# A change to a kernel

A Trainium2 kernel in raw Bass. Each change is traced through the code before it is run; then its result is given, and at the end why.

## The kernel

This version passes the check below.

~~~python
import concourse.bass as bass
from concourse import mybir
from contextlib import ExitStack
import numpy as np
N_TABLES = 26
N_MATRIX = 8
def lookup_order(sizes):
    smallest = sorted(range(len(sizes)), key=lambda f: (sizes[f], f))[:N_MATRIX]
    return [f for f in range(len(sizes)) if f not in smallest] + sorted(smallest)
def pair_rows(first_row, order):
    vector = [0] + [1 + f for f in order]
    n_vec = len(vector)
    rows, cols = np.triu_indices(n_vec, k=1)
    place = np.zeros((n_vec, n_vec), dtype=np.int64)
    place[rows, cols] = np.arange(len(rows))
    place[cols, rows] = np.arange(len(rows))
    return np.array([first_row + place[vector[n], vector[(n + k) % n_vec]]
                     for n in range(n_vec) for k in range(1, n_vec // 2 + 1)])
def dlrm_tower(nc, dense, ids_gather, ids_matrix, gather_tables, matrix_tables,
               w1_dense, w1_pairs, w1_again, b1, w2, b2, w3, y):
    fp32 = mybir.dt.float32
    fp32r = mybir.dt.float32r
    ALU = mybir.AluOpType
    ACT = mybir.ActivationFunctionType
    P = 128
    B, D = dense.shape
    NGT = len(gather_tables)
    NMT = len(matrix_tables)
    NT_ = 1 + NGT
    NV = NT_ + NMT
    PITCH = 32
    KD = NV // 2
    NC = 3
    KP = NV * KD // NC
    Q = 32
    NQ = P // Q
    U = 2
    UB = U * P
    TURNS = B // UB
    G4 = 4
    NG = -(-NT_ // G4)
    MG = -(-NMT // 2)
    KV = 125
    CV = [t.shape[0] // KV for t in matrix_tables]
    RING = 3
    EARLY = RING
    H1 = w1_dense.shape[1]
    H2 = w2.shape[1]
    C1, C2 = H1 // P, H2 // P
    assert all(t.shape[0] % KV == 0 for t in matrix_tables)
    groups = [list(range(g * G4, min(NT_, (g + 1) * G4))) for g in range(NG)]
    gathers = [len([v for v in g if v > 0]) for g in groups]
    ctx = ExitStack()
    with ctx:
        def sb(name, shape, dt=fp32):
            return ctx.enter_context(nc.sbuf_tensor(name, shape, dt))
        def pb(name, shape):
            return ctx.enter_context(nc.psum_tensor(name, shape, fp32))
        def sem(name):
            return ctx.enter_context(nc.semaphore(name))
        index = [sb(f"index{u}", [P, NGT], mybir.dt.int32) for u in range(U)]
        rows = [sb(f"rows{u}", [P, NT_ * D]) for u in range(U)]
        vecs = [sb(f"vecs{u}", [D, P, NV]) for u in range(U)]
        ids_early = sb("ids_early", [KV, EARLY, UB], mybir.dt.int32)
        ids_late = sb("ids_late", [KV, NMT - EARLY, UB], mybir.dt.int32)
        row_no = sb("row_no", [KV, 1], mybir.dt.int32)
        row_nof = sb("row_nof", [KV, 1])
        select = [sb(f"select{i}", [KV, max(CV[i::RING]), UB], fp32r) for i in range(RING)]
        staged = sb("staged", [P, 2 * max(CV) * D])
        table_raw = [staged[0:KV, i * max(CV) * D:(i + 1) * max(CV) * D].rearrange("p (c d) -> p c d", d=D)
                     for i in range(2)]
        table_hi = [sb(f"table_hi{m}", [KV, CV[m], D], fp32r) for m in range(NMT)]
        table_lo = [sb(f"table_lo{m}", [KV, CV[m], D], fp32r) for m in range(NMT)]
        GRAM = (NV + KD) * PITCH
        gram_b = sb("gram_b", [P, U * GRAM])
        assert C1 * UB + C2 * UB + U * NV * KD <= 2 * max(CV) * D
        h1_t = staged[:, 0:C1 * UB].rearrange("p (c b) -> p c b", b=UB)
        h2_t = staged[:, C1 * UB:(C1 + C2) * UB].rearrange("p (c b) -> p c b", b=UB)
        pairs_b = [staged[:, (C1 + C2) * UB + u * NV * KD:(C1 + C2) * UB + (u + 1) * NV * KD]
                   for u in range(U)]
        pairs_hi = sb("pairs_hi", [KP, NC, UB], fp32r)
        pairs_lo = sb("pairs_lo", [KP, NC, UB], fp32r)
        dense_hi = sb("dense_hi", [D, UB], fp32r)
        dense_lo = sb("dense_lo", [D, UB], fp32r)
        h1_hi = sb("h1_hi", [P, C1, UB], fp32r)
        h1_lo = sb("h1_lo", [P, C1, UB], fp32r)
        y_row = sb("y_row", [1, UB])
        ident = sb("ident", [P, P])
        w1d = sb("w1d", [D, H1])
        w1e = sb("w1e", [D, H1])
        assert NC * H1 + C1 * H2 <= U * GRAM
        w1p = gram_b[0:KP, 0:NC * H1].rearrange("p (c n) -> p c n", n=H1)
        w2s = gram_b[:, NC * H1:NC * H1 + C1 * H2].rearrange("p (c n) -> p c n", n=H2)
        w1s_hi = sb("w1s_hi", [D, H1], fp32r)
        w1s_lo = sb("w1s_lo", [D, H1], fp32r)
        w1p_hi = sb("w1p_hi", [KP, NC, H1], fp32r)
        w1p_lo = sb("w1p_lo", [KP, NC, H1], fp32r)
        w2_hi = sb("w2_hi", [P, C1, H2], fp32r)
        w2_lo = sb("w2_lo", [P, C1, H2], fp32r)
        w3s = sb("w3s", [P, C2])
        b1s = sb("b1s", [P, C1])
        b2s = sb("b2s", [P, C2])
        vec_ps = [pb(f"vec_ps{i}", [P, 512]) for i in range(2)]
        gram_ps = pb("gram_ps", [P, Q * PITCH])
        pair_ps = pb("pair_ps", [P, 512])
        h1_ps = pb("h1_ps", [P, C1, UB])
        h2_ps = pb("h2_ps", [P, C2, UB])
        index_in = [sem(f"index_in{u}") for u in range(U)]
        dense_in = [sem(f"dense_in{u}") for u in range(U)]
        early_in = sem("early_in")
        late_in = sem("late_in")
        table_in = [sem(f"table_in{i}") for i in range(2)]
        gathered = [[sem(f"gathered{u}_{g}") for g in range(NG)] for u in range(U)]
        tiles_begun = sem("tiles_begun")
        weights_in = sem("weights_in")
        ident_zero = sem("ident_zero")
        ident_ready = sem("ident_ready")
        row_no_made = sem("row_no_made")
        row_no_ready = sem("row_no_ready")
        hi_ready = sem("hi_ready")
        lo_ready = sem("lo_ready")
        w1_summed = sem("w1_summed")
        weights_hi = sem("weights_hi")
        weights_lo = sem("weights_lo")
        ids_ahead = sem("ids_ahead")
        gram_cleared = sem("gram_cleared")
        selected = sem("selected")
        looked_up = sem("looked_up")
        looked_kept = sem("looked_kept")
        vec_made = sem("vec_made")
        kept_act = sem("kept_act")
        kept_dve = sem("kept_dve")
        gram_made = sem("gram_made")
        gram_kept = sem("gram_kept")
        pairs_picked = sem("pairs_picked")
        pairs_made = sem("pairs_made")
        pairs_high = sem("pairs_high")
        pairs_low = sem("pairs_low")
        dense_high = sem("dense_high")
        dense_low = sem("dense_low")
        h1_made = sem("h1_made")
        h1_kept = sem("h1_kept")
        h1_high = sem("h1_high")
        h1_low = sem("h1_low")
        h2_made = sem("h2_made")
        h2_kept = sem("h2_kept")
        y_made = sem("y_made")
        y_kept = sem("y_kept")
        y_out = sem("y_out")
        FILLS = MG + U * NG
        def fill_of(u, g):
            return MG + u * NG + g
        def by_act(u, g):
            return fill_of(u, g) % 2 == 0
        def groups_kept(engine_is_act, upto):
            return len([f for f in range(MG, upto + 1) if (f % 2 == 0) == engine_is_act])
        PER_ACT = groups_kept(True, FILLS - 1)
        PER_DVE = groups_kept(False, FILLS - 1)
        def wait_bank(pe, turn, fill, first):
            last = fill - 2
            if last < 0:
                if first:
                    return
                last = max(f for f in range(FILLS) if f % 2 == fill % 2)
                if last % 2 == 0:
                    pe.wait_ge(kept_act, turn * PER_ACT)
                else:
                    pe.wait_ge(kept_dve, turn * PER_DVE)
            elif last < MG:
                pe.wait_ge(looked_kept, turn * MG + (last + 1))
            elif last % 2 == 0:
                pe.wait_ge(kept_act, turn * PER_ACT + groups_kept(True, last))
            else:
                pe.wait_ge(kept_dve, turn * PER_DVE + groups_kept(False, last))
        block = ctx.enter_context(nc.Block())
        ids_g = ids_gather.rearrange("(t p) f -> t p f", p=P)
        dense_rows = dense.rearrange("(t p) d -> t p d", p=P)
        y_rows = y.rearrange("(t b) o -> t o b", b=UB)
        ROUNDS = TURNS - 1 + U
        ALL = slice(0, UB)
        TILE = [slice(u * P, (u + 1) * P) for u in range(U)]
        ids_m = ids_matrix.rearrange("f (t b) -> t f b", b=UB)
        def on_all(turn, lo, hi):
            return ids_m[turn, lo:hi, :].rearrange("f (o b) -> o f b", o=1).broadcast_to([KV, hi - lo, UB])
        @block.sync
        def _(sp):
            for u in range(U):
                sp.dma_start(index[u][:, :], ids_g[u, :, :]).then_inc(index_in[u], 16)
            sp.dma_start(ids_early[:, :, :], on_all(0, 0, EARLY)).then_inc(early_in, 16)
            for m in range(NMT):
                if m >= 2:
                    sp.wait_ge(lo_ready, m - 1)
                sp.dma_start(table_raw[m % 2][:, 0:CV[m], :],
                             matrix_tables[m].rearrange("(c k) d -> k c d", k=KV)).then_inc(table_in[m % 2], 16)
                if m == 1:
                    sp.dma_start(ids_late[:, :, :], on_all(0, EARLY, NMT)).then_inc(late_in, 16)
                    for u in range(U):
                        sp.dma_start(rows[u][:, 0:D], dense_rows[u, :, :]).then_inc(dense_in[u], 16)
            with sp.Fori(1, TURNS) as i:
                sp.wait_ge(selected, (i - 1) * NMT + EARLY)
                sp.dma_start(ids_early[:, :, :], on_all(i, 0, EARLY)).then_inc(early_in, 16)
                sp.wait_ge(selected, i * NMT)
                sp.dma_start(ids_late[:, :, :], on_all(i, EARLY, NMT)).then_inc(late_in, 16)
                for u in range(U):
                    sp.wait_ge(vec_made, (i * U + (u - U + 1)) * NG)
                    sp.dma_start(index[u][:, :], ids_g[i * U + u, :, :]).then_inc(index_in[u], 16)
                    sp.dma_start(rows[u][:, 0:D], dense_rows[i * U + u, :, :]).then_inc(dense_in[u], 16)
        @block.gpsimd
        def _(pool):
            nc.gpsimd.iota(row_no[:, :], pattern=[[0, 1]], base=0, channel_multiplier=1).then_inc(row_no_made, 1)
            nc.gpsimd.memset(ident[:, :], 0.0).then_inc(ident_zero, 1)
            pool.wait_ge(ident_zero, 1)
            nc.gpsimd.affine_select(out=ident[:, :], in_=ident[:, :], compare_op=ALU.not_equal, fill=1.0, base=0,
                                    pattern=[[-1, P]], channel_multiplier=1).then_inc(ident_ready, 1)
            def gather_tile(turn, u, first):
                if not first:
                    pool.wait_ge(vec_made, (turn * U + (u - U + 1)) * NG)
                pool.wait_ge(index_in[u], (turn + 1) * 16)
                pool.sem_inc(tiles_begun, 1)
                for g in range(NG):
                    for v in groups[g]:
                        if v > 0:
                            nc.gpsimd.indirect_dma_start(
                                out=rows[u][:, v * D:(v + 1) * D], out_offset=None, in_=gather_tables[v - 1][:, :],
                                in_offset=bass.IndirectOffsetOnAxis(ap=index[u][:, v - 1:v], axis=0),
                            ).then_inc(gathered[u][g], 16)
            for u in range(U):
                gather_tile(0, u, True)
            with pool.Fori(1, TURNS) as i:
                for u in range(U):
                    gather_tile(i, u, False)
        @block.tensor
        def _(pe):
            def look_up(turn, group, first):
                wait_bank(pe, turn, group, first)
                for m in range(2 * group, min(2 * group + 2, NMT)):
                    if first:
                        pe.wait_ge(hi_ready, m + 1)
                        pe.wait_ge(lo_ready, m + 1)
                    pe.wait_ge(selected, turn * NMT + (m + 1))
                    out = vec_ps[group % 2][:, (m % 2) * UB:(m % 2 + 1) * UB]
                    for c in range(CV[m]):
                        nc.tensor.matmul(out, table_hi[m][:, c, :], select[m % RING][:, c, :], start=c == 0, stop=False)
                        last = nc.tensor.matmul(out, table_lo[m][:, c, :], select[m % RING][:, c, :], start=False,
                                                stop=c == CV[m] - 1)
                    last.then_inc(looked_up, 1)
            def tile_vectors(turn, u, first):
                for g in range(NG):
                    if g == 0:
                        pe.wait_ge(dense_in[u], (turn + 1) * 16)
                    pe.wait_ge(gathered[u][g], (turn + 1) * (16 * gathers[g]))
                    fill = fill_of(u, g)
                    wait_bank(pe, turn, fill, first)
                    for k, v in enumerate(groups[g]):
                        last = nc.tensor.transpose(vec_ps[fill % 2][:, k * P:(k + 1) * P],
                                                   rows[u][:, v * D:(v + 1) * D], ident[:, :])
                    last.then_inc(vec_made, 1)
            def tile_gram(turn, u, first):
                pe.wait_ge(kept_act, turn * PER_ACT + groups_kept(True, fill_of(u, NG - 1)))
                pe.wait_ge(kept_dve, turn * PER_DVE + groups_kept(False, fill_of(u, NG - 1)))
                pe.wait_ge(looked_kept, (turn + 1) * MG)
                if not (first and u == 0):
                    pe.wait_ge(gram_kept, turn * U + u)
                for j in range(Q):
                    for q in range(NQ):
                        mine = vecs[u][:, q * Q + j, :]
                        last = nc.tensor.matmul(gram_ps[q * Q:q * Q + NV, j * PITCH:j * PITCH + NV], mine, mine,
                                                start=True, stop=True)
                last.then_inc(gram_made, 1)
            def tile_pairs(turn, u, first):
                pe.wait_ge(pairs_picked, turn * U + (u + 1))
                if not (first and u == 0):
                    pe.wait_ge(pairs_high, turn * U + u)
                    pe.wait_ge(pairs_low, turn * U + u)
                for c in range(NC):
                    last = nc.tensor.transpose(pair_ps[0:KP, c * P:(c + 1) * P], pairs_b[u][:, c * KP:(c + 1) * KP],
                                               ident[:, :])
                last.then_inc(pairs_made, 1)
            def products(out, w_hi, w_lo, x_hi, x_lo, start, stop):
                nc.tensor.matmul(out, w_hi, x_lo, start=start, stop=False)
                nc.tensor.matmul(out, w_lo, x_hi, start=False, stop=False)
                return nc.tensor.matmul(out, w_hi, x_hi, start=False, stop=stop)
            def layer1(rnd, cols, tiles, first):
                for part in (pairs_high, pairs_low, dense_high, dense_low):
                    pe.wait_ge(part, tiles)
                if not first:
                    pe.wait_ge(h1_kept, rnd * C1)
                for o in range(C1):
                    out, rows_o = h1_ps[:, o, cols], slice(o * P, (o + 1) * P)
                    products(out, w1s_hi[:, rows_o], w1s_lo[:, rows_o], dense_hi[:, cols], dense_lo[:, cols], True, False)
                    for c in range(NC):
                        last = products(out, w1p_hi[:, c, rows_o], w1p_lo[:, c, rows_o], pairs_hi[:, c, cols],
                                        pairs_lo[:, c, cols], False, c == NC - 1)
                    last.then_inc(h1_made, 1)
            def layer2(rnd, cols, first):
                if not first:
                    pe.wait_ge(y_kept, rnd)
                pe.wait_ge(h1_high, (rnd + 1) * (C1 // 2))
                pe.wait_ge(h1_low, (rnd + 1) * (C1 // 2))
                for o in range(C2):
                    rows_o = slice(o * P, (o + 1) * P)
                    for c in range(C1):
                        last = products(h2_ps[:, o, cols], w2_hi[:, c, rows_o], w2_lo[:, c, rows_o], h1_hi[:, c, cols],
                                        h1_lo[:, c, cols], c == 0, c == C1 - 1)
                    last.then_inc(h2_made, 1)
            def layer3(rnd, cols):
                pe.wait_ge(h2_kept, (rnd + 1) * C2)
                for c in range(C2):
                    last = nc.tensor.matmul(h2_ps[0:1, 0, cols], w3s[:, c:c + 1], h2_t[:, c, cols], start=c == 0,
                                            stop=c == C2 - 1)
                last.then_inc(y_made, 1)
            def turn_all(turn, before, first, second, last=False):
                for group in range(MG):
                    look_up(turn, group, first)
                    if group == 1 and not first:
                        tile_pairs(before, U - 1, False)
                tile_vectors(turn, 0, first)
                if not first:
                    layer1(before, ALL, before * U + U, second)
                tile_gram(turn, 0, first)
                if not first:
                    layer2(before, ALL, second)
                if last:
                    tile_pairs(turn, 0, first)
                    layer3(before, ALL)
                    layer1(turn, TILE[0], turn * U + 1, False)
                    layer2(turn, TILE[0], False)
                    layer3(turn, TILE[0])
                    tile_vectors(turn, 1, first)
                else:
                    tile_vectors(turn, 1, first)
                    tile_pairs(turn, 0, first)
                    if not first:
                        layer3(before, ALL)
                tile_gram(turn, 1, first)
            pe.wait_ge(ident_ready, 1)
            pe.wait_ge(gram_cleared, 1)
            turn_all(0, None, True, False)
            pe.wait_ge(weights_hi, 3)
            pe.wait_ge(weights_lo, 3)
            turn_all(1, 0, False, True)
            with pe.Fori(2, TURNS - 1) as i:
                turn_all(i, i - 1, False, False)
            turn_all(TURNS - 1, TURNS - 2, False, False, last=True)
            tile_pairs(TURNS - 1, U - 1, False)
            layer1(ROUNDS - 1, TILE[1], TURNS * U, False)
            layer2(ROUNDS - 1, TILE[1], False)
            layer3(ROUNDS - 1, TILE[1])
        @block.scalar
        def _(act):
            act.dma_start(w1d[:, :], w1_dense[:, :]).then_inc(weights_in, 16)
            act.dma_start(w1e[:, :], w1_again[:, :]).then_inc(weights_in, 16)
            act.dma_start(w1p, w1_pairs.rearrange("(c k) n -> k c n", k=KP)).then_inc(weights_in, 16)
            act.dma_start(w2s, w2.rearrange("(c k) n -> k c n", k=P)).then_inc(weights_in, 16)
            with nc.allow_non_contiguous_dma(reason="small columns, once"):
                act.dma_start(w3s[:, :], w3.rearrange("(c k) o -> k (c o)", k=P)).then_inc(weights_in, 16)
                act.dma_start(b1s[:, :], b1.rearrange("(c k) -> k c", k=P)).then_inc(weights_in, 16)
                act.dma_start(b2s[:, :], b2.rearrange("(c k) -> k c", k=P)).then_inc(weights_in, 16)
            for m in range(NMT):
                act.wait_ge(table_in[m % 2], (m // 2 + 1) * 16)
                nc.scalar.copy(table_hi[m][:, :, :], table_raw[m % 2][:, 0:CV[m], :]).then_inc(hi_ready, 1)
            def keep_looked_up(turn, group, first):
                n = min(2, NMT - 2 * group)
                act.wait_ge(looked_up, turn * NMT + (2 * group + n))
                if group == 0 and not first:
                    act.wait_ge(gram_made, turn * U)
                at = NT_ + 2 * group
                for u in range(U):
                    src = vec_ps[group % 2][:, 0:n * UB].rearrange("p (m u b) -> p u b m", u=U, b=P)
                    last = nc.scalar.copy(vecs[u][:, :, at:at + n], src[:, u])
                last.then_inc(looked_kept, 1)
            def keep_pairs(turn, u):
                act.wait_ge(pairs_made, turn * U + (u + 1))
                nc.scalar.copy(pairs_hi[:, :, TILE[u]],
                               pair_ps[0:KP, 0:NC * P].rearrange("p (c b) -> p c b", b=P)).then_inc(pairs_high, 1)
            def keep_vectors(turn, u):
                for g in range(NG):
                    bank = vec_ps[fill_of(u, g) % 2]
                    if not by_act(u, g):
                        continue
                    act.wait_ge(vec_made, turn * (U * NG) + (u * NG + g + 1))
                    n = len(groups[g])
                    nc.scalar.copy(vecs[u][:, :, g * G4:g * G4 + n],
                                   bank[:, 0:n * P].rearrange("p (v b) -> p b v", b=P)).then_inc(kept_act, 1)
            def keep_dense(turn, u):
                act.wait_ge(kept_act, turn * PER_ACT + groups_kept(True, fill_of(u, NG - 1)))
                act.wait_ge(kept_dve, turn * PER_DVE + groups_kept(False, fill_of(u, NG - 1)))
                nc.scalar.copy(dense_hi[:, TILE[u]], vecs[u][:, :, 0]).then_inc(dense_high, 1)
            def relu1(rnd, cols, first):
                if not first:
                    act.wait_ge(h2_made, rnd * C2)
                for o in range(C1):
                    act.wait_ge(h1_made, rnd * C1 + (o // 2 * 2 + 2))
                    nc.scalar.activation(h1_t[:, o, cols], h1_ps[:, o, cols], ACT.Relu,
                                         bias=b1s[:, o:o + 1]).then_inc(h1_kept, 1)
                    if o % 2:
                        act.wait_ge(h1_kept, rnd * C1 + (o + 1))
                        nc.scalar.copy(h1_hi[:, o - 1:o + 1, cols], h1_t[:, o - 1:o + 1, cols]).then_inc(h1_high, 1)
            def relu2(rnd, cols, first):
                if not first:
                    act.wait_ge(y_made, rnd)
                act.wait_ge(h2_made, (rnd + 1) * C2)
                for o in range(C2):
                    nc.scalar.activation(h2_t[:, o, cols], h2_ps[:, o, cols], ACT.Relu,
                                         bias=b2s[:, o:o + 1]).then_inc(h2_kept, 1)
            def give_y(turn, rnd, cols, first):
                act.wait_ge(y_made, rnd + 1)
                if not first:
                    act.wait_ge(y_out, rnd * 16)
                nc.scalar.copy(y_row[:, cols], h2_ps[0:1, 0, cols]).then_inc(y_kept, 1)
                act.wait_ge(y_kept, rnd + 1)
                act.dma_start(y_rows[turn, :, cols], y_row[:, cols]).then_inc(y_out, 16)
            def turn_all(turn, before, first, second, last=False):
                for group in range(MG):
                    keep_looked_up(turn, group, first)
                    if group == 1 and not first:
                        keep_pairs(before, U - 1)
                if first:
                    act.wait_ge(weights_in, 7 * 16)
                    nc.scalar.copy(w1p_hi[:, :, :], w1p).then_inc(weights_hi, 1)
                    nc.scalar.copy(w2_hi[:, :, :], w2s).then_inc(weights_hi, 1)
                    act.wait_ge(w1_summed, 1)
                    nc.scalar.copy(w1s_hi[:, :], w1d[:, :]).then_inc(weights_hi, 1)
                keep_vectors(turn, 0)
                if not first:
                    relu1(before, ALL, second)
                keep_dense(turn, 0)
                if not first:
                    relu2(before, ALL, second)
                if last:
                    keep_pairs(turn, 0)
                    give_y(before, before, ALL, second)
                    relu1(turn, TILE[0], False)
                    relu2(turn, TILE[0], False)
                    give_y(turn, turn, TILE[0], False)
                    keep_vectors(turn, 1)
                    keep_dense(turn, 1)
                else:
                    keep_vectors(turn, 1)
                    keep_dense(turn, 1)
                    keep_pairs(turn, 0)
                    if not first:
                        give_y(before, before, ALL, second)
            turn_all(0, None, True, False)
            turn_all(1, 0, False, True)
            with act.Fori(2, TURNS - 1) as i:
                turn_all(i, i - 1, False, False)
            turn_all(TURNS - 1, TURNS - 2, False, False, last=True)
            keep_pairs(TURNS - 1, U - 1)
            relu1(ROUNDS - 1, TILE[1], False)
            relu2(ROUNDS - 1, TILE[1], False)
            give_y(TURNS - 1, ROUNDS - 1, TILE[1], False)
            act.wait_ge(y_out, ROUNDS * 16)
        @block.vector
        def _(dve):
            nc.vector.memset(gram_ps[:, :], 0.0).then_inc(gram_cleared, 1)
            dve.wait_ge(row_no_made, 1)
            nc.vector.tensor_copy(row_nof[:, :], row_no[:, :]).then_inc(row_no_ready, 1)
            def split_table(m):
                dve.wait_ge(hi_ready, m + 1)
                nc.vector.tensor_tensor(table_lo[m][:, :, :], table_raw[m % 2][:, 0:CV[m], :],
                                        table_hi[m][:, :, :].bitcast(fp32), ALU.subtract).then_inc(lo_ready, 1)
            def make_ahead(turn, late):
                half = ids_late if late else ids_early
                dve.wait_ge(late_in if late else early_in, (turn + 1) * 16)
                nc.vector.tensor_scalar(half[:, :, :], half[:, :, :], row_nof[:, 0:1],
                                        None, ALU.subtract).then_inc(ids_ahead, 1)
            def make_selection(turn, m, first):
                if m in (0, EARLY):
                    late = int(m == EARLY)
                    make_ahead(turn, late)
                    dve.wait_ge(ids_ahead, turn * 2 + (late + 1))
                if m >= RING:
                    dve.wait_ge(looked_up, turn * NMT + (m - RING + 1))
                elif not first:
                    last_user = max(n for n in range(NMT) if n % RING == m % RING)
                    dve.wait_ge(looked_up, turn * NMT + (last_user + 1 - NMT))
                ids = ids_early[:, m, :] if m < EARLY else ids_late[:, m - EARLY, :]
                for c in range(CV[m]):
                    last = nc.vector.tensor_scalar(select[m % RING][:, c, :], ids, float(c * KV), None, ALU.is_equal)
                last.then_inc(selected, 1)
            def lower_pairs(turn, u):
                dve.wait_ge(pairs_high, turn * U + (u + 1))
                nc.vector.tensor_tensor(pairs_lo[:, :, TILE[u]], pair_ps[0:KP, 0:NC * P].rearrange("p (c b) -> p c b", b=P),
                                        pairs_hi[:, :, TILE[u]].bitcast(fp32), ALU.subtract).then_inc(pairs_low, 1)
            def lower_dense(turn, u):
                dve.wait_ge(dense_high, turn * U + (u + 1))
                nc.vector.tensor_tensor(dense_lo[:, TILE[u]], vecs[u][:, :, 0], dense_hi[:, TILE[u]].bitcast(fp32),
                                        ALU.subtract).then_inc(dense_low, 1)
            def lower_h1(rnd, cols):
                for bank in range(C1 // 2):
                    two = slice(2 * bank, 2 * bank + 2)
                    dve.wait_ge(h1_high, rnd * (C1 // 2) + (bank + 1))
                    nc.vector.tensor_tensor(h1_lo[:, two, cols], h1_t[:, two, cols], h1_hi[:, two, cols].bitcast(fp32),
                                            ALU.subtract).then_inc(h1_low, 1)
            def split_weights():
                dve.wait_ge(weights_in, 7 * 16)
                nc.vector.tensor_tensor(w1d[:, :], w1d[:, :], w1e[:, :], ALU.add).then_inc(w1_summed, 1)
                for n, (lo, hi, w) in enumerate(((w1p_lo[:, :, :], w1p_hi[:, :, :], w1p), (w2_lo[:, :, :], w2_hi[:, :, :], w2s),
                                                 (w1s_lo[:, :], w1s_hi[:, :], w1d[:, :]))):
                    dve.wait_ge(weights_hi, n + 1)
                    nc.vector.tensor_tensor(lo, w, hi.bitcast(fp32), ALU.subtract).then_inc(weights_lo, 1)
            def keep_vectors(turn, u, first):
                for g in range(NG):
                    if by_act(u, g):
                        continue
                    dve.wait_ge(vec_made, turn * (U * NG) + (u * NG + g + 1))
                    n = len(groups[g])
                    nc.vector.tensor_copy(vecs[u][:, :, g * G4:g * G4 + n],
                                          vec_ps[fill_of(u, g) % 2][:, 0:n * P].rearrange("p (v b) -> p b v", b=P)
                                          ).then_inc(kept_dve, 1)
            def turn_products(turn, u, first):
                dve.wait_ge(gram_made, turn * U + (u + 1))
                if not first:
                    dve.wait_ge(pairs_made, turn * U + (u - U + 1))
                src = gram_ps[:, :].rearrange("p (j m) -> p m j", m=PITCH)
                nc.vector.transpose(gram_b[:, u * GRAM:u * GRAM + NV * PITCH], src[:, 0:NV, :])
                nc.vector.transpose(gram_b[:, u * GRAM + NV * PITCH:(u + 1) * GRAM], src[:, 0:KD, :]).then_inc(gram_kept, 1)
                dve.wait_ge(gram_kept, turn * U + (u + 1))
                picked = bass.AP(gram_b, u * GRAM + PITCH, [[U * GRAM, P], [PITCH + 1, NV], [PITCH, KD]])
                nc.vector.tensor_copy(pairs_b[u].rearrange("p (n k) -> p n k", k=KD),
                                      picked).then_inc(pairs_picked, 1)
            def turn_all(turn, before, first, second, last):
                for m in range(EARLY, NMT):
                    if first:
                        split_table(m)
                    make_selection(turn, m, first)
                if first:
                    split_weights()
                else:
                    lower_pairs(before, U - 1)
                keep_vectors(turn, 0, first)
                if not last:
                    for m in range(2):
                        make_selection(turn + 1, m, False)
                if not first:
                    lower_h1(before, ALL)
                lower_dense(turn, 0)
                if not last:
                    make_selection(turn + 1, EARLY - 1, False)
                turn_products(turn, 0, first)
                if last:
                    lower_pairs(turn, 0)
                    lower_h1(turn, TILE[0])
                    keep_vectors(turn, 1, first)
                    lower_dense(turn, 1)
                else:
                    keep_vectors(turn, 1, first)
                    lower_dense(turn, 1)
                    lower_pairs(turn, 0)
                turn_products(turn, 1, first)
            dve.wait_ge(row_no_ready, 1)
            for m in range(EARLY):
                split_table(m)
                make_selection(0, m, True)
            turn_all(0, None, True, False, False)
            with dve.Fori(1, TURNS - 1) as i:
                turn_all(i, i - 1, False, False, False)
            turn_all(TURNS - 1, TURNS - 2, False, False, True)
            lower_pairs(TURNS - 1, U - 1)
            lower_h1(ROUNDS - 1, TILE[1])
def kernel(r_dense_proj, ids, W_top1, b_top1, W_top2, b_top2, W_top3, **tables):
    import concourse.bacc as bacc
    from concourse.bass_utils import run_bass_kernel_spmd
    nc = bacc.Bacc("TRN2", target_bir_lowering=False, num_devices=1, dynamic_dma_scratch_size=8192)
    arrays = {}
    def given(name, a):
        a = np.ascontiguousarray(a)
        arrays[name] = a
        return nc.dram_tensor(name, a.shape, mybir.dt.from_np(a.dtype), kind="ExternalInput").ap()
    D = r_dense_proj.shape[1]
    W = np.asarray(W_top1)
    ids = np.asarray(ids)
    order = lookup_order([tables[f"tbl_{f}"].shape[0] for f in range(N_TABLES)])
    gather, matrix = order[:-N_MATRIX], order[-N_MATRIX:]
    args = [
        given("dense", r_dense_proj), given("ids_gather", ids[:, gather]), given("ids_matrix", ids[:, matrix].T),
        [given(f"tbl_{f}", tables[f"tbl_{f}"]) for f in gather],
        [given(f"tbl_{f}", tables[f"tbl_{f}"]) for f in matrix],
        given("w1_dense", W[0:D]), given("w1_pairs", W[pair_rows(D, order)]), given("w1_again", W[W.shape[0] - D:]),
        given("b1", b_top1), given("w2", W_top2), given("b2", b_top2), given("w3", W_top3),
    ]
    y = nc.dram_tensor("y", (r_dense_proj.shape[0], W_top3.shape[1]), mybir.dt.float32, kind="ExternalOutput").ap()
    dlrm_tower(nc, *args, y)
    r = run_bass_kernel_spmd(nc, [arrays], core_ids=[0])
    return r.results[0]["y"]
~~~

## The check

Each version is built for the chip and then run in the instruction-level simulator with its race detector on. The run must end, and the outputs must be finite and agree with the reference within bounds. A version can fail by a data race, a semaphore race, a deadlock, NaN or inf, wrong values, a read of memory that it has not written, or a refusal by the build. The simulator fills memory that was never written with NaN and refuses most reads of bytes that still belong to an earlier tile.

## Change 1, to the kernel above

~~~diff
--- before.py
+++ after.py
@@ -6,7 +6,7 @@
 N_MATRIX = 8
 def lookup_order(sizes):
     smallest = sorted(range(len(sizes)), key=lambda f: (sizes[f], f))[:N_MATRIX]
-    return [f for f in range(len(sizes)) if f not in smallest] + sorted(smallest)
+    return [f for f in range(len(sizes)) if f not in smallest] + smallest
 def pair_rows(first_row, order):
     vector = [0] + [1 + f for f in order]
     n_vec = len(vector)
@@ -100,9 +100,9 @@
         w3s = sb("w3s", [P, C2])
         b1s = sb("b1s", [P, C1])
         b2s = sb("b2s", [P, C2])
-        vec_ps = [pb(f"vec_ps{i}", [P, 512]) for i in range(2)]
+        vec_ps = [pb(f"vec_ps{i}", [P, 512]) for i in range(3)]
         gram_ps = pb("gram_ps", [P, Q * PITCH])
-        pair_ps = pb("pair_ps", [P, 512])
+        pair_ps = vec_ps[2]
         h1_ps = pb("h1_ps", [P, C1, UB])
         h2_ps = pb("h2_ps", [P, C2, UB])
         index_in = [sem(f"index_in{u}") for u in range(U)]
@@ -147,31 +147,42 @@
         y_made = sem("y_made")
         y_kept = sem("y_kept")
         y_out = sem("y_out")
-        FILLS = MG + U * NG
-        def fill_of(u, g):
-            return MG + u * NG + g
-        def by_act(u, g):
-            return fill_of(u, g) % 2 == 0
-        def groups_kept(engine_is_act, upto):
-            return len([f for f in range(MG, upto + 1) if (f % 2 == 0) == engine_is_act])
-        PER_ACT = groups_kept(True, FILLS - 1)
-        PER_DVE = groups_kept(False, FILLS - 1)
-        def wait_bank(pe, turn, fill, first):
-            last = fill - 2
-            if last < 0:
-                if first:
-                    return
-                last = max(f for f in range(FILLS) if f % 2 == fill % 2)
-                if last % 2 == 0:
-                    pe.wait_ge(kept_act, turn * PER_ACT)
-                else:
-                    pe.wait_ge(kept_dve, turn * PER_DVE)
-            elif last < MG:
-                pe.wait_ge(looked_kept, turn * MG + (last + 1))
-            elif last % 2 == 0:
-                pe.wait_ge(kept_act, turn * PER_ACT + groups_kept(True, last))
+        T_PER_TURN = U * NG
+        LOOKED = [("M", g) for g in range(MG)]
+        LOOKED_FIRST = LOOKED
+        LOOKED_LATER = LOOKED[:2] + [("X", U - 1 - U)] + LOOKED[2:]
+        T_FIRST = [("T", k) for k in range(NG)]
+        T_SECOND = [("T", k) for k in range(NG, T_PER_TURN)]
+        USUAL = LOOKED_LATER + T_FIRST + T_SECOND + [("X", 0)]
+        IN_FIRST_TURN = LOOKED_FIRST + T_FIRST + T_SECOND + [("X", 0)]
+        IN_LAST_TURN = LOOKED_LATER + T_FIRST + [("X", 0)] + T_SECOND + [("X", U - 1)]
+        def bank_of(user):
+            kind, n = user
+            return {"M": n % 2, "T": n % 3, "X": 2}[kind]
+        def by_act(k):
+            return k % 2 == 0
+        def groups_kept(engine_is_act, k):
+            return len([i for i in range(k + 1) if by_act(i) == engine_is_act])
+        PER_ACT = groups_kept(True, T_PER_TURN - 1)
+        PER_DVE = groups_kept(False, T_PER_TURN - 1)
+        def wait_emptied(pe, turn, user, turns_ago):
+            kind, n = user
+            if kind == "M":
+                pe.wait_ge(looked_kept, turn * MG + (n + 1 - turns_ago * MG))
+            elif kind == "X":
+                pe.wait_ge(pairs_high, turn * U + (n + 1 - turns_ago * U))
+                pe.wait_ge(pairs_low, turn * U + (n + 1 - turns_ago * U))
+            elif by_act(n):
+                pe.wait_ge(kept_act, turn * PER_ACT + (groups_kept(True, n) - turns_ago * PER_ACT))
             else:
-                pe.wait_ge(kept_dve, turn * PER_DVE + groups_kept(False, last))
+                pe.wait_ge(kept_dve, turn * PER_DVE + (groups_kept(False, n) - turns_ago * PER_DVE))
+        def wait_bank(pe, turn, user, first, last=False):
+            users = IN_FIRST_TURN if first else IN_LAST_TURN if last else USUAL
+            before = [x for x in users[:users.index(user)] if bank_of(x) == bank_of(user)]
+            if before:
+                wait_emptied(pe, turn, before[-1], 0)
+            elif not first:
+                wait_emptied(pe, turn, [x for x in USUAL if bank_of(x) == bank_of(user)][-1], 1)
         block = ctx.enter_context(nc.Block())
         ids_g = ids_gather.rearrange("(t p) f -> t p f", p=P)
         dense_rows = dense.rearrange("(t p) d -> t p d", p=P)
@@ -232,32 +243,32 @@
         @block.tensor
         def _(pe):
             def look_up(turn, group, first):
-                wait_bank(pe, turn, group, first)
+                wait_bank(pe, turn, ("M", group), first)
                 for m in range(2 * group, min(2 * group + 2, NMT)):
                     if first:
                         pe.wait_ge(hi_ready, m + 1)
                         pe.wait_ge(lo_ready, m + 1)
                     pe.wait_ge(selected, turn * NMT + (m + 1))
-                    out = vec_ps[group % 2][:, (m % 2) * UB:(m % 2 + 1) * UB]
+                    out = vec_ps[bank_of(("M", group))][:, (m % 2) * UB:(m % 2 + 1) * UB]
                     for c in range(CV[m]):
                         nc.tensor.matmul(out, table_hi[m][:, c, :], select[m % RING][:, c, :], start=c == 0, stop=False)
                         last = nc.tensor.matmul(out, table_lo[m][:, c, :], select[m % RING][:, c, :], start=False,
                                                 stop=c == CV[m] - 1)
                     last.then_inc(looked_up, 1)
-            def tile_vectors(turn, u, first):
+            def tile_vectors(turn, u, first, last_turn=False):
                 for g in range(NG):
                     if g == 0:
                         pe.wait_ge(dense_in[u], (turn + 1) * 16)
                     pe.wait_ge(gathered[u][g], (turn + 1) * (16 * gathers[g]))
-                    fill = fill_of(u, g)
-                    wait_bank(pe, turn, fill, first)
+                    mine = ("T", u * NG + g)
+                    wait_bank(pe, turn, mine, first, last_turn)
                     for k, v in enumerate(groups[g]):
-                        last = nc.tensor.transpose(vec_ps[fill % 2][:, k * P:(k + 1) * P],
+                        last = nc.tensor.transpose(vec_ps[bank_of(mine)][:, k * P:(k + 1) * P],
                                                    rows[u][:, v * D:(v + 1) * D], ident[:, :])
                     last.then_inc(vec_made, 1)
             def tile_gram(turn, u, first):
-                pe.wait_ge(kept_act, turn * PER_ACT + groups_kept(True, fill_of(u, NG - 1)))
-                pe.wait_ge(kept_dve, turn * PER_DVE + groups_kept(False, fill_of(u, NG - 1)))
+                pe.wait_ge(kept_act, turn * PER_ACT + groups_kept(True, u * NG + NG - 1))
+                pe.wait_ge(kept_dve, turn * PER_DVE + groups_kept(False, u * NG + NG - 1))
                 pe.wait_ge(looked_kept, (turn + 1) * MG)
                 if not (first and u == 0):
                     pe.wait_ge(gram_kept, turn * U + u)
@@ -267,11 +278,10 @@
                         last = nc.tensor.matmul(gram_ps[q * Q:q * Q + NV, j * PITCH:j * PITCH + NV], mine, mine,
                                                 start=True, stop=True)
                 last.then_inc(gram_made, 1)
-            def tile_pairs(turn, u, first):
-                pe.wait_ge(pairs_picked, turn * U + (u + 1))
-                if not (first and u == 0):
-                    pe.wait_ge(pairs_high, turn * U + u)
-                    pe.wait_ge(pairs_low, turn * U + u)
+            def tile_pairs(turn, tile, first, last_turn=False):
+                u = tile % U
+                pe.wait_ge(pairs_picked, turn * U + (tile + 1))
+                wait_bank(pe, turn, ("X", tile), first, last_turn)
                 for c in range(NC):
                     last = nc.tensor.transpose(pair_ps[0:KP, c * P:(c + 1) * P], pairs_b[u][:, c * KP:(c + 1) * KP],
                                                ident[:, :])
@@ -313,7 +323,7 @@
                 for group in range(MG):
                     look_up(turn, group, first)
                     if group == 1 and not first:
-                        tile_pairs(before, U - 1, False)
+                        tile_pairs(turn, -1, False)
                 tile_vectors(turn, 0, first)
                 if not first:
                     layer1(before, ALL, before * U + U, second)
@@ -321,12 +331,12 @@
                 if not first:
                     layer2(before, ALL, second)
                 if last:
-                    tile_pairs(turn, 0, first)
+                    tile_pairs(turn, 0, first, True)
                     layer3(before, ALL)
                     layer1(turn, TILE[0], turn * U + 1, False)
                     layer2(turn, TILE[0], False)
                     layer3(turn, TILE[0])
-                    tile_vectors(turn, 1, first)
+                    tile_vectors(turn, 1, first, True)
                 else:
                     tile_vectors(turn, 1, first)
                     tile_pairs(turn, 0, first)
@@ -342,21 +352,22 @@
             with pe.Fori(2, TURNS - 1) as i:
                 turn_all(i, i - 1, False, False)
             turn_all(TURNS - 1, TURNS - 2, False, False, last=True)
-            tile_pairs(TURNS - 1, U - 1, False)
+            tile_pairs(TURNS - 1, U - 1, False, True)
             layer1(ROUNDS - 1, TILE[1], TURNS * U, False)
             layer2(ROUNDS - 1, TILE[1], False)
             layer3(ROUNDS - 1, TILE[1])
         @block.scalar
         def _(act):
-            act.dma_start(w1d[:, :], w1_dense[:, :]).then_inc(weights_in, 16)
-            act.dma_start(w1e[:, :], w1_again[:, :]).then_inc(weights_in, 16)
-            act.dma_start(w1p, w1_pairs.rearrange("(c k) n -> k c n", k=KP)).then_inc(weights_in, 16)
-            act.dma_start(w2s, w2.rearrange("(c k) n -> k c n", k=P)).then_inc(weights_in, 16)
-            with nc.allow_non_contiguous_dma(reason="small columns, once"):
-                act.dma_start(w3s[:, :], w3.rearrange("(c k) o -> k (c o)", k=P)).then_inc(weights_in, 16)
-                act.dma_start(b1s[:, :], b1.rearrange("(c k) -> k c", k=P)).then_inc(weights_in, 16)
-                act.dma_start(b2s[:, :], b2.rearrange("(c k) -> k c", k=P)).then_inc(weights_in, 16)
-            for m in range(NMT):
+            def load_weights():
+                act.dma_start(w1d[:, :], w1_dense[:, :]).then_inc(weights_in, 16)
+                act.dma_start(w1e[:, :], w1_again[:, :]).then_inc(weights_in, 16)
+                act.dma_start(w1p, w1_pairs.rearrange("(c k) n -> k c n", k=KP)).then_inc(weights_in, 16)
+                act.dma_start(w2s, w2.rearrange("(c k) n -> k c n", k=P)).then_inc(weights_in, 16)
+                with nc.allow_non_contiguous_dma(reason="small columns, once"):
+                    act.dma_start(w3s[:, :], w3.rearrange("(c k) o -> k (c o)", k=P)).then_inc(weights_in, 16)
+                    act.dma_start(b1s[:, :], b1.rearrange("(c k) -> k c", k=P)).then_inc(weights_in, 16)
+                    act.dma_start(b2s[:, :], b2.rearrange("(c k) -> k c", k=P)).then_inc(weights_in, 16)
+            def raise_table(m):
                 act.wait_ge(table_in[m % 2], (m // 2 + 1) * 16)
                 nc.scalar.copy(table_hi[m][:, :, :], table_raw[m % 2][:, 0:CV[m], :]).then_inc(hi_ready, 1)
             def keep_looked_up(turn, group, first):
@@ -366,7 +377,7 @@
                     act.wait_ge(gram_made, turn * U)
                 at = NT_ + 2 * group
                 for u in range(U):
-                    src = vec_ps[group % 2][:, 0:n * UB].rearrange("p (m u b) -> p u b m", u=U, b=P)
+                    src = vec_ps[bank_of(("M", group))][:, 0:n * UB].rearrange("p (m u b) -> p u b m", u=U, b=P)
                     last = nc.scalar.copy(vecs[u][:, :, at:at + n], src[:, u])
                 last.then_inc(looked_kept, 1)
             def keep_pairs(turn, u):
@@ -375,16 +386,17 @@
                                pair_ps[0:KP, 0:NC * P].rearrange("p (c b) -> p c b", b=P)).then_inc(pairs_high, 1)
             def keep_vectors(turn, u):
                 for g in range(NG):
-                    bank = vec_ps[fill_of(u, g) % 2]
-                    if not by_act(u, g):
+                    k = u * NG + g
+                    bank = vec_ps[bank_of(("T", k))]
+                    if not by_act(k):
                         continue
                     act.wait_ge(vec_made, turn * (U * NG) + (u * NG + g + 1))
                     n = len(groups[g])
                     nc.scalar.copy(vecs[u][:, :, g * G4:g * G4 + n],
                                    bank[:, 0:n * P].rearrange("p (v b) -> p b v", b=P)).then_inc(kept_act, 1)
             def keep_dense(turn, u):
-                act.wait_ge(kept_act, turn * PER_ACT + groups_kept(True, fill_of(u, NG - 1)))
-                act.wait_ge(kept_dve, turn * PER_DVE + groups_kept(False, fill_of(u, NG - 1)))
+                act.wait_ge(kept_act, turn * PER_ACT + groups_kept(True, u * NG + NG - 1))
+                act.wait_ge(kept_dve, turn * PER_DVE + groups_kept(False, u * NG + NG - 1))
                 nc.scalar.copy(dense_hi[:, TILE[u]], vecs[u][:, :, 0]).then_inc(dense_high, 1)
             def relu1(rnd, cols, first):
                 if not first:
@@ -412,15 +424,12 @@
                 act.dma_start(y_rows[turn, :, cols], y_row[:, cols]).then_inc(y_out, 16)
             def turn_all(turn, before, first, second, last=False):
                 for group in range(MG):
+                    if first:
+                        for m in range(2 * group + 2, min(2 * group + 4, NMT)):
+                            raise_table(m)
                     keep_looked_up(turn, group, first)
                     if group == 1 and not first:
                         keep_pairs(before, U - 1)
-                if first:
-                    act.wait_ge(weights_in, 7 * 16)
-                    nc.scalar.copy(w1p_hi[:, :, :], w1p).then_inc(weights_hi, 1)
-                    nc.scalar.copy(w2_hi[:, :, :], w2s).then_inc(weights_hi, 1)
-                    act.wait_ge(w1_summed, 1)
-                    nc.scalar.copy(w1s_hi[:, :], w1d[:, :]).then_inc(weights_hi, 1)
                 keep_vectors(turn, 0)
                 if not first:
                     relu1(before, ALL, second)
@@ -439,8 +448,17 @@
                     keep_vectors(turn, 1)
                     keep_dense(turn, 1)
                     keep_pairs(turn, 0)
+                    if first:
+                        act.wait_ge(weights_in, 7 * 16)
+                        nc.scalar.copy(w1p_hi[:, :, :], w1p).then_inc(weights_hi, 1)
+                        nc.scalar.copy(w2_hi[:, :, :], w2s).then_inc(weights_hi, 1)
+                        act.wait_ge(w1_summed, 1)
+                        nc.scalar.copy(w1s_hi[:, :], w1d[:, :]).then_inc(weights_hi, 1)
                     if not first:
                         give_y(before, before, ALL, second)
+            for m in range(2):
+                raise_table(m)
+            load_weights()
             turn_all(0, None, True, False)
             turn_all(1, 0, False, True)
             with act.Fori(2, TURNS - 1) as i:
@@ -502,12 +520,12 @@
                     nc.vector.tensor_tensor(lo, w, hi.bitcast(fp32), ALU.subtract).then_inc(weights_lo, 1)
             def keep_vectors(turn, u, first):
                 for g in range(NG):
-                    if by_act(u, g):
+                    if by_act(u * NG + g):
                         continue
                     dve.wait_ge(vec_made, turn * (U * NG) + (u * NG + g + 1))
                     n = len(groups[g])
                     nc.vector.tensor_copy(vecs[u][:, :, g * G4:g * G4 + n],
-                                          vec_ps[fill_of(u, g) % 2][:, 0:n * P].rearrange("p (v b) -> p b v", b=P)
+                                          vec_ps[bank_of(("T", u * NG + g))][:, 0:n * P].rearrange("p (v b) -> p b v", b=P)
                                           ).then_inc(kept_dve, 1)
             def turn_products(turn, u, first):
                 dve.wait_ge(gram_made, turn * U + (u + 1))
@@ -525,9 +543,7 @@
                     if first:
                         split_table(m)
                     make_selection(turn, m, first)
-                if first:
-                    split_weights()
-                else:
+                if not first:
                     lower_pairs(before, U - 1)
                 keep_vectors(turn, 0, first)
                 if not last:
@@ -548,11 +564,14 @@
                     keep_vectors(turn, 1, first)
                     lower_dense(turn, 1)
                     lower_pairs(turn, 0)
+                if first:
+                    split_weights()
                 turn_products(turn, 1, first)
             dve.wait_ge(row_no_ready, 1)
             for m in range(EARLY):
+                make_selection(0, m, True)
+            for m in range(EARLY):
                 split_table(m)
-                make_selection(0, m, True)
             turn_all(0, None, True, False, False)
             with dve.Fori(1, TURNS - 1) as i:
                 turn_all(i, i - 1, False, False, False)
~~~

### Trace

1. The hunks, in order.
- `lookup_order` returns `smallest` in size order. It sets the matrix table order, `CV`, the widths of `select`, and the weight rows.
- `vec_ps` becomes three banks, and `pair_ps` is `vec_ps[2]`.
- `FILLS`/`fill_of` give way to user lists, `bank_of`, `wait_emptied` and a new `wait_bank`.
- PE `look_up`, `tile_vectors`, `tile_gram` and `tile_pairs` use these.
- ACT: the weight loads become `load_weights`, the table copies become `raise_table`, spread through turn 0, and the `weights_hi` copies move to the end of turn 0.
- DVE: `split_weights` moves to just before `turn_products(0, 1)`, and the first three selections come before the first three `split_table` calls.

2. Order of tables. `kernel` derives `gather`, `matrix` and `pair_rows(D, order)` from one `order`. `ids[:, matrix]` and the table list use the same list. A permutation therefore keeps every pair tied to its row of W. `select[i]` has width `max(CV[i::RING])`, indexed by `m % RING`, which covers each m. `staged` depends on `max(CV)` only. The widths of `select` may grow, but table sizes are not printed, so a total cannot be formed.

3. PSUM space. Before: two `vec_ps` banks, one `pair_ps`. After: three `vec_ps`, and `pair_ps` is one of them. `gram_ps` is 32*32 fp32, two banks. The number of banks is unchanged. `pair_ps[0:KP, 0:384]` fits in 512 columns.

4. Does the new bank scheme ever let PE overwrite a bank still being read? With 26 tables, NT_ = 19, NG = 5, MG = 4, and T users run 0 to 9. PER_ACT = 5, PER_DVE = 5.
- First turn: T0 uses bank 0 after M2 (`looked_kept` 3). T1 uses bank 1 after M3 (4). T2 uses bank 2, with no earlier user. T5 uses bank 2 after T2 (`kept_act` 2). X0 follows T8 (`kept_act` 5).
- Usual turn i: M0 follows T9 of the turn before, `kept_dve >= 5i`. M1 follows T7, `5i + 4 - 5`. X-1 follows X0 of the turn before, `pairs_high` and `pairs_low >= 2i - 1`. T2 follows X-1, both `>= 2i`.
- Last turn: X0 follows T2 (`kept_act` 5i + 2), T5 follows X0 (`pairs_*` 2i + 1), X1 follows T8.
Each count names the last reader of the bank. The reader of `pair_ps` is ACT then DVE, and `lower_pairs` waits `pairs_high`, so these two do not meet in the bank. The bank scheme holds.

5. Can the interleaved table copies deadlock? SP loads table m after `lo_ready >= m - 1`.
- ACT raises 0 and 1; DVE makes selections 0 to 2 from `early_in`, then splits 0, 1, 2. Split 2 needs `hi_ready` 3, given by `raise_table(2)`, before `keep_looked_up(0)`, whose table load needs `lo_ready` 1. It progresses.
- Table 3 needs `lo_ready` 2. DVE then splits 3 and waits `looked_up` 1 for selection 3; PE has tables 0 and 1 and selections 0 and 1.
- Table 5 needs `lo_ready` 4, from split 3. Table 7 needs `lo_ready` 6, from split 5, which follows selection 4 (`looked_up` 2).
- Tables 6 and 7 are raised before `keep_looked_up(2)`; PE needs only `looked_kept` 1 for M2 and 2 for M3, already possible.
No cycle. At the end of turn 0, ACT passes `keep_pairs(0, 0)`, then waits `weights_in` 112 and `w1_summed`; DVE reaches `split_weights` after `lower_pairs(0, 0)`, which needs only `pairs_high` 1. PE waits for `weights_hi` 3 only after turn 0. This closes too.

6. Who owns the bytes of `w1p` and `w2s` while their split is delayed? `w1p = gram_b[0:KP, 0:NC * H1]` and `w2s = gram_b[:, NC * H1:...]`. KD = 13, KP = 27*13/3 = 117, GRAM = (27 + 13)*32 = 1280 columns. `w1p` starts at column 0 on partitions 0 to 116.

7. Which instructions write `gram_b` in turn 0? `turn_products(0, 0, True)` does `nc.vector.transpose(gram_b[:, u * GRAM:u * GRAM + NV * PITCH], ...)`: columns 0 to 863, then 864 to 1279. Its waits are `gram_made >= 1`; the `pairs_made` wait is skipped on `first`. In the new DVE order this comes before `keep_vectors(turn, 1)`, `lower_dense`, `lower_pairs`, and only then `split_weights`. Previously `split_weights` sat before `keep_vectors(turn, 0)`, so its `weights_in` 112 wait and its reads all preceded the first transpose. That wait left with the move.

8. Does any other path order the weight DMA before the transpose? `gram_made` 1 comes from PE, which by then has waited on `ident_ready`, `gram_cleared`, lookups, `kept_*` and `looked_kept`. ACT supplies `kept_act` and `looked_kept` after issuing `load_weights()`, but its first `act.wait_ge(weights_in, 7 * 16)` is now after `keep_pairs(0, 0)`. That itself waits `pairs_made` 1, downstream of the transpose. The Trainium skill's DMA page says the completion semaphore is the ordering available; issuing the load on ACT earlier does not show the data landed. So the DMA write of `w1p` and the DVE write of columns 0 to 1279 are unordered.

9. What if the DMA lands first? Then the transposes destroy `w1p`, and ACT's `nc.scalar.copy(w1p_hi[:, :, :], w1p)` reads Gram products as weights; layer 1 would be wrong. ACT's read is ordered after the transpose through `pairs_picked` and `pairs_made`, so it is a value fault rather than a race. `turn_products(0, 1)` follows `split_weights`, which waits for all three `weights_hi`, so it is ordered with the copies.

10. Weighing. The bank rotation and the table order hold, and no cycle appears. The aliased weights fail on every schedule: an unordered pair of writes on `gram_b` comes first, in turn 0, and wrong layer-1 weights follow. With the race detector on, the expected first failure is a data race between the ACT-queue weight DMA and the DVE transpose; wrong values are the second candidate.

Verdict before the run: it fails with a data race (chance of passing: 3 in 100).

### Result

The version failed with a data race.

~~~text
RaceCondition: Single-core race (core 0)
WRITE(gram_b) without proper synchronization with prior op WRITE(gram_b) that updates weights_in to 48, but this WRITE only waited on weights_in >= 0. The prior op is SDMA packets on HWDGE queue of Activation (qActDynamicHW) engines 0,1,2,3,4,5,6,7,8,9,10,11,12 (#2 on engine 0).
Prior Instruction I-2815 : ACT DMACopy out=[dt.float32@gram_b_set:[[2560, 117], [512, 3], [1, 512]]] in=[dt.float32@w1_pairs_set:[[512, 117], [59904, 3], [1, 512]]] queue=qActDynamicHW mode=Copy oob_is_err=True cce_op=AluOpType.bypass single_packet=False ant_dge_precooked=True  update:S[weights_in]+=16
Current Instruction I-3271 : DVE StreamTranspose wait:S[gram_made]>=1 out=[dt.float32@gram_b_set:[[2560, 128], [1, 864]]] in=[dt.float32@gram_ps_set:[[1024, 128], [1, 27], [32, 32]]] 
~~~

## Trying a fix

Step 8 found it. I-2815 is the `w1p` load, which takes `weights_in` to 48; I-3271 is the first transpose of `turn_products(0, 0)`, 864 columns, waiting only for `gram_made`. The whole split must come between them, after the first tile's vectors.

~~~diff
--- before.py
+++ after.py
@@ -435,4 +435,10 @@
                     relu1(before, ALL, second)
                 keep_dense(turn, 0)
+                if first:
+                    act.wait_ge(weights_in, 7 * 16)
+                    nc.scalar.copy(w1p_hi[:, :, :], w1p).then_inc(weights_hi, 1)
+                    nc.scalar.copy(w2_hi[:, :, :], w2s).then_inc(weights_hi, 1)
+                    act.wait_ge(w1_summed, 1)
+                    nc.scalar.copy(w1s_hi[:, :], w1d[:, :]).then_inc(weights_hi, 1)
                 if not first:
                     relu2(before, ALL, second)
@@ -449,10 +455,4 @@
                     keep_dense(turn, 1)
                     keep_pairs(turn, 0)
-                    if first:
-                        act.wait_ge(weights_in, 7 * 16)
-                        nc.scalar.copy(w1p_hi[:, :, :], w1p).then_inc(weights_hi, 1)
-                        nc.scalar.copy(w2_hi[:, :, :], w2s).then_inc(weights_hi, 1)
-                        act.wait_ge(w1_summed, 1)
-                        nc.scalar.copy(w1s_hi[:, :], w1d[:, :]).then_inc(weights_hi, 1)
                     if not first:
                         give_y(before, before, ALL, second)
@@ -555,4 +555,7 @@
                 if not last:
                     make_selection(turn + 1, EARLY - 1, False)
+                if first:
+                    split_weights()
+                    dve.wait_ge(weights_lo, 3)
                 turn_products(turn, 0, first)
                 if last:
@@ -565,6 +568,4 @@
                     lower_dense(turn, 1)
                     lower_pairs(turn, 0)
-                if first:
-                    split_weights()
                 turn_products(turn, 1, first)
             dve.wait_ge(row_no_ready, 1)
~~~

Before the first transpose, DVE now waits for `weights_in` 112, `weights_hi` 3 and `weights_lo` 3, so the loads and both engines' reads of `gram_b` are over. The new risk is a cycle: ACT reaches its copies after `keep_dense(0, 0)`, whose `kept_dve` counts DVE has already given, and `w1_summed` precedes DVE's waits. No space is added. A fault hidden in the rotated banks is the remaining doubt, and a small one. Chance of passing: 90 in 100.

The patched version passed the check.

The run confirms this order for the check; the patched version was not run on a chip. The patch cures the fault. It gives up delaying the weight split past the first transpose. The patch was not run without `dve.wait_ge(weights_lo, 3)`, so no run shows whether that line is needed. "The whole split must come between them, after the first tile's vectors" is too strict in two ways. The split may come before the first tile's vectors: the starting kernel split the weights before `keep_vectors(turn, 0, first)`. Nor must all of it precede the first transpose: `turn_products(0, 0)` writes columns 0 to 1279 of `gram_b`, while `w2s` starts at column NC * H1 = 1536 and `w1d` is a tensor of its own, so only the landing and the reads of `w1p` must come first. "`w1_summed` precedes DVE's waits" holds for `weights_hi` and `weights_lo`; DVE's wait for `weights_in` comes before it and needs only the loads.

## Why change 1 failed

The deciding rule, from the Trainium skill's DMA page, is that only the full completion count shows that the data has landed. Before the change, `split_weights()` ahead of `keep_vectors(turn, 0, first)` put the landing and ACT's reads before every transpose.

A chip can be harmed (not run): a DMA landing before the transposes loses weights before ACT copies them, and one landing during them can mix weights into the Gram data.

The trace in hindsight. The trace's verdict and the try's forecast were right. Steps 7 and 8 decided it.

Step 10 is false in "fail on every schedule" with "wrong layer-1 weights follow". ACT still waits for `weights_in` 112, so a DMA landing after `picked` has been read leaves both the Gram data and the weights intact. Only the missing order is there on every schedule. Step 9's overwrite, conditional on an early landing, stands as a second consequence. The patched version does not have it, since both engines read the weights first.

The patched version keeps the three-bank rotation and the interleaved table copies, which settles the questions of steps 4 and 5 for this check. In step 5, "PE needs only `looked_kept` 1 for M2 and 2 for M3" is true of the bank waits alone: in turn 0 `look_up` also waits for `hi_ready`, `lo_ready` and `selected`. The conclusion that there is no cycle stands.

To carry over. When a wait and its reads move later in a kernel whose buffers share bytes, list every write to those bytes that they used to precede, and check that the code still orders the DMA's completion, and every read of the data that this write would destroy, before each one.
